# A change to a kernel

A Trainium2 kernel in raw Bass. Each change is traced through the code before it is run; then its result is given, and at the end why.

## The inputs

From the reference program:

~~~python
kernel_name = 'mk_adaln_ffn_d2_seqx_r8_8e58f4'
~~~

The reference program's inputs, by name, type and shape:

~~~text
x: float32 [4, 256, 256]
cond_2048: float32 [4, 256]
L0_cond_W_emb: float32 [256, 512]
L0_cond_b_emb: float32 [512]
L0_cond_g_norm: float32 [256]
L0_cond_W_qkv: float32 [256, 768]
L0_cond_g_q: float32 [16]
L0_cond_g_k: float32 [16]
L0_cond_W_out: float32 [256, 256]
L0_ffn_w1: float32 [1024, 256]
L0_ffn_b1: float32 [1024]
L0_ffn_w2: float32 [256, 1024]
L0_ffn_b2: float32 [256]
L1_cond_rms_weight: float32 [256]
L1_cond_Wk: float32 [256, 256]
L1_cond_Wo: float32 [256, 256]
L1_cond_ln_gamma: float32 [256]
L1_cond_ln_beta: float32 [256]
L1_ffn_W_syn: float32 [1024, 256]
L1_ffn_b_syn: float32 [1024]
L1_ffn_W_out: float32 [256, 1024]
L1_ffn_b_out: float32 [256]
L1_ffn_gamma: float32 [256]
L1_ffn_beta: float32 [256]
~~~

## The kernel

This version passes the check below. Parts that the changes do not touch are left out, as marked.

~~~python
from contextlib import ExitStack
import concourse.bass as bass
from concourse import mybir
F32 = mybir.dt.float32
BF16 = mybir.dt.bfloat16
FP16 = mybir.dt.float16
I32 = mybir.dt.int32
ALU = mybir.AluOpType
ACT = mybir.ActivationFunctionType
AX = mybir.AxisListType
P = 128
B, S, D = 4, 256, 256
T = B * S // P
TPB = S // P
KD = D // P
HEADS = 16
DH = D // HEADS
PAIRS = HEADS // 2
HID = 1024
FT = HID // P
# ... lines 21 to 34 left out
NCOLS = _lay(COLS, [("cond", KD * B), ("b_emb", 2 * KD), ("g_norm", KD), ("b1", FT), ("ln_gamma", KD),
                    ("ln_beta", KD)])
NROWS = _lay(ROWS, [("g_q", DH), ("g_k", DH), ("b2", D), ("b_out", D), ("gamma", D), ("beta", D),
                    ("ln_gamma", D), ("ln_beta", D), ("rms_w", D), ("query", D), ("b_syn", HID)])
NEWTON = (1.0, 0.8, 0.6, 0.4)
# ... lines 40 to 43 left out
def build(nc, x, cols, rows, w_emb, w_qkv, w_out, w1, w2, wk_t, wo_t, wsyn_t, wout_t, out):
    ctx = ExitStack()
    with ctx:
        def sb(name, shape, dt=F32):
            return ctx.enter_context(nc.sbuf_tensor(name, shape, dt))
        def sem(name):
            return ctx.enter_context(nc.semaphore(name))
        pairs = [ctx.enter_context(nc.psum_tensor(f"banks{2 * i}{2 * i + 1}", [P, 1024], F32)) for i in range(4)]
        def bank(i):
            return pairs[i // 2][:, (i % 2) * 512:(i % 2) * 512 + 512]
        ident = sb("ident", [P, P])
# ... lines 55 to 63 left out
        newton_c = sb("newton_c", [P, len(NEWTON)])
# ... lines 65 to 69 left out
        def r(name):
            return row[:, ROWS[name][0]:ROWS[name][1]]
# ... lines 72 to 75 left out
        w2s = sb("w2s", [P, KD, HID])
# ... lines 77 to 82 left out
        wsyn = sb("wsyn", [P, KD, HID])
        wfin = sb("wfin", [P, FT, D])
        tsyn = sb("tsyn", [P, KD, HID], FP16)
        tfin = wfin
        bsyn3 = w2s[0:96, 0, 0:HID // 2].bitcast(BF16)
        xs = sb("xs", [P, T, D])
        xr = sb("xr", [P, T, D])
        xnT = sb("xnT", [P, KD, B * S])
        early = sb("early", [P, 4, 2 * 2 * D])
        qkn = early[:, 0, :].rearrange("p (i a n) -> p i a n", i=2, a=2)
        sq = early[:, 1, :].rearrange("p (i n) -> p i n", i=2)
        qst = early[:, 2, :].bitcast(FP16).rearrange("p (i h s d) -> p i h s d", i=2, h=HEADS, s=4)
        kst = early[:, 3, :].bitcast(FP16).rearrange("p (i h s d) -> p i h s d", i=2, h=HEADS, s=4)
        stacks = sb("stacks", [P, 2, PAIRS, B * S], FP16)
        qT, kT = stacks[:, 0], stacks[:, 1]
        vaug = sb("vaug", [P, T, HEADS, 2 * DH])
# ... lines 99 to 107 left out
        x1 = xs
        xb2 = sb("xb2", [P, T, D])
        x1b = wsyn[:, :, :].rearrange("p k n -> p (k n)").rearrange("p (t d) -> p t d", t=T)
# ... lines 111 to 115 left out
        hT = probs[:, 2:4]
# ... lines 117 to 119 left out
        tmp = w2s[:, 1, :]
        fin, fin_g, x4, xh = [late[:, j].rearrange("p (i d) -> p i d", i=2) for j in range(4)]
# ... lines 122 to 127 left out
        gg = sb("gg", [P, DH])
# ... lines 129 to 131 left out
        ssq = sb("ssq", [P, 2, 2 * HEADS])
        msq = sb("msq", [P, 2, 2 * HEADS])
        rqk = sb("rqk", [P, 2, 2 * HEADS])
        rsum = sb("rsum", [P, 2, HEADS])
# ... lines 136 to 142 left out
        s2 = sb("s2", [P, KD])
        s2i = sb("s2i", [P, KD])
        sc1 = sb("sc1", [P, FT])
        diag = early[:, 1, 0:KD * P].rearrange("p (m n) -> p m n", m=KD)
# ... lines 147 to 149 left out
        wsum = sb("wsum", [P, 2])
# ... lines 151 to 156 left out
        sfin = sb("sfin", [P, 1])
# ... lines 158 to 181 left out
        na = sb("na", [P, T, len(NEWTON)])
        nb = sb("nb", [P, T, len(NEWTON)])
        nt = sb("nt", [P, T, len(NEWTON) + 1])
        ne = sb("ne", [P, T])
        signs = sb("signs", [P, T, len(NEWTON)])
# ... lines 187 to 201 left out
        (ld_col, ld_gain, ld_row, ld_emb, ld_qkv, ld_out, ld_w1, ld_w2, ld_wk, ld_wo, ld_syn, ld_fin) = [
# ... lines 203 to 205 left out
        pool_step = sem("pool_step")
# ... lines 207 to 227 left out
        k_hi = sem("k_hi")
        q_lo = sem("q_lo")
        k_lo = sem("k_lo")
        qT_ready = sem("qT_ready")
        kT_ready = sem("kT_ready")
# ... lines 233 to 246 left out
        w2_inv = sem("w2_inv")
# ... lines 248 to 252 left out
        w_summed = sem("w_summed")
# ... lines 254 to 258 left out
        diag_ready = sem("diag_ready")
# ... lines 260 to 275 left out
        x1_ready = sem("x1_ready")
# ... lines 277 to 292 left out
        xhat_ready = sem("xhat_ready")
        x2T_ready = sem("x2T_ready")
        x2T_moved = sem("x2T_moved")
# ... lines 296 to 301 stand in the diff
        z_relu = sem("z_relu")
        guess = [sem(f"guess{i}") for i in range(len(NEWTON) + 1)]
        counted = [sem(f"counted{i}") for i in range(len(NEWTON))]
# ... lines 305 to 311 left out
        x4_stats = sem("x4_stats")
# ... lines 313 to 319 left out
        steps = {"pool": 0, "dve": 0}
        def chain(eng, which, s, ins):
            steps[which] += 1
            ins.then_inc(s, 1)
            eng.wait_ge(s, steps[which])
        block = ctx.enter_context(nc.Block())
        @block.sync
        def _(sp):
            sp.dma_start(col[:, :], cols).then_inc(ld_col, 16)
            for b in range(B):
                sp.dma_start(xs[:, TPB * b:TPB * b + TPB, :],
                             x[S * b:S * b + S, :].rearrange("(t p) d -> p t d", p=P)).then_inc(ld_x[b], 16)
                if b == 0:
                    sp.dma_start(wemb[:, :, :], w_emb.rearrange("(k p) n -> p k n", p=P)).then_inc(ld_emb, 16)
                    sp.dma_start(row[:, 0:2 * DH], rows[:, 0:2 * DH].broadcast_to([P, 2 * DH])).then_inc(ld_gain, 16)
                    sp.dma_start(wqkv[:, :, :], w_qkv.rearrange("(k p) n -> p k n", p=P)).then_inc(ld_qkv, 16)
            sp.dma_start(row[:, 2 * DH:NROWS], rows[:, 2 * DH:NROWS].broadcast_to([P, NROWS - 2 * DH])).then_inc(ld_row, 16)
            for dst, src, s in ((w1s, w1, ld_w1), (wout, w_out, ld_out), (w2s, w2, ld_w2), (wsyn, wsyn_t, ld_syn),
                                (wfin, wout_t, ld_fin), (wk, wk_t, ld_wk), (wo, wo_t, ld_wo)):
# ... lines 339 to 345 left out
        def _(pool):
            def step(ins):
                chain(pool, "pool", pool_step, ins)
            def rstd(out_, mean_sq, sums, scale, eps):
                step(pool.tensor_scalar(mean_sq, sums, scale, eps, ALU.mult, ALU.add))
                return pool.tensor_tensor(out_, mean_sq, neg_half[0:out_.shape[0], 0:out_.shape[1]], ALU.pow)
            step(pool.memset(ident[:, :], 0.0))
            pool.affine_select(out=ident[:, :], in_=ident[:, :], compare_op=ALU.not_equal, fill=1.0, base=0,
# ... lines 354 to 365 left out
            for j, f in enumerate(NEWTON):
# ... lines 367 to 370 left out
            pool.memset(vaug[:, :, :, DH:2 * DH], 1.0).then_inc(consts, 3)
            pool.wait_ge(gg_ready, 1)
            pool.tensor_copy(ggt[:, :].rearrange("p (h d) -> p h d", h=HEADS),
                             gg[:, :].unsqueeze(1).broadcast_to([P, HEADS, DH])).then_inc(ggt_ready, 1)
            pool.wait_ge(ggt_ready, 1)
            for t in range(T):
                i = t % 2
                pool.wait_ge(qk_normed, t + 1)
                pool.tensor_tensor(qkn[:, i, 1, :], qkn[:, i, 1, :], ggt[:, :], ALU.mult).then_inc(k_gained, 1)
                pool.wait_ge(k_gained, t + 1)
                if t >= 2:
                    pool.wait_ge(kT_ready, t - 1)
# ... lines 383 to 395 stand in the diff
            for t in range(T):
                pool.tensor_tensor(xb2[:, t, :], xs[:, t, :], r("b2"), ALU.add).then_inc(xb2_ready, 1)
            pool.wait_ge(syn_inv, 1)
            step(pool.tensor_scalar(bs, r("b_syn"), ssyn_inv[:, 0:1], 1.0, ALU.mult, ALU.mult))
            for j in range(3):
                step(pool.tensor_scalar(bsyn3[32 * j:32 * j + 32, :], bs[32 * j:32 * j + 32, :], 1.0, 1.0, ALU.mult,
                                        ALU.mult))
                if j < 2:
                    step(pool.tensor_scalar(bsb, bs, 1.0, 1.0, ALU.mult, ALU.mult))
                    step(pool.tensor_tensor(bs, bs, bsb, ALU.subtract))
            pool.tensor_tensor(lnbo, r("ln_beta"), r("b_out"), ALU.add).then_inc(bsyn_ready, 1)
# ... lines 407 to 410 left out
            for f in POOL_F:
                step(pool.tensor_scalar(hid[:, f, :], hid[:, f, :], sx_inv[:, 1:2], ROUND, ALU.mult, ALU.add))
                pool.tensor_scalar(hq[:, f, :], hid[:, f, :], 1.0, -ROUND, ALU.mult, ALU.add).then_inc(hq_pool, 1)
# ... lines 414 to 428 stand in the diff
                                   ALU.mult).then_inc(x2_hi, 1)
            def ln1(b):
# ... lines 431 to 433 left out
            def guess0(t):
                pool.wait_ge(z_relu, t + 1)
                pool.tensor_scalar(nt[:, t, 0:1], zsum[:, t:t + 1], -START, 0.0, ALU.mult, ALU.add).then_inc(guess[0], 1)
                step(pool.tensor_scalar(na[:, t, :], newton_c[:, :], zsum[:, t:t + 1], 1.0, ALU.mult, ALU.mult))
                pool.tensor_scalar(nb[:, t, :], na[:, t, :], float(HID - 2 * AIM), 0.0, ALU.mult, ALU.add)
            def newton(i, t):
                pool.wait_ge(counted[i], t + 1)
                step(pool.tensor_scalar(ne[:, t:t + 1], signs[:, t, i:i + 1], na[:, t, i:i + 1], nb[:, t, i:i + 1],
                                        ALU.mult, ALU.add))
                ins = pool.tensor_tensor(nt[:, t, i + 1:i + 2], nt[:, t, i:i + 1], ne[:, t:t + 1], ALU.add)
                if i + 1 < len(NEWTON):
                    ins.then_inc(guess[i + 1], 1)
                else:
                    step(ins)
                    pool.tensor_scalar(tpos[:, t:t + 1], nt[:, t, i + 1:i + 2], -1.0, 0.0, ALU.mult,
                                       ALU.add).then_inc(guess[i + 1], 1)
            def final_rstd(t):
                pool.wait_ge(x4_stats, t + 1)
                rstd(rs2[:, t:t + 1], ve2[:, t:t + 1], mv2[:, t, 1:2], 1.0, 1e-5).then_inc(x4_rstd, 1)
            def final(t):
                pool.wait_ge(x4_hat, t + 1)
                step(pool.tensor_tensor(fin_g[:, t % 2, :], xh[:, t % 2, :], r("gamma"), ALU.mult))
                if t >= 2:
                    pool.wait_ge(stored[t % 2], 16 * (t // 2))
                pool.tensor_tensor(fin[:, t % 2, :], fin_g[:, t % 2, :], x1b[:, t, :], ALU.add).then_inc(fin_ready, 1)
            for b in range(B):
                ln1(b)
# ... lines 461 to 484 stand in the diff
                act.wait_ge(xT_ready, b + 1)
                for k in range(KD):
                    nc.scalar.activation(xnT[:, k, S * b:S * b + S], bank(0)[:, S * k:S * k + S], ACT.Identity,
                                         bias=mod_b[:, k, b:b + 1], scale=mod_a[:, k, b:b + 1]).then_inc(xT_moved, 1)
# ... lines 489 to 497 left out
            def rms_qk(t):
                act.wait_ge(qk_summed, t + 1)
                nc.scalar.activation(msq[:, t % 2, :], ssq[:, t % 2, :], ACT.Sqrt, bias=eps_qk[:, 0:1],
                                     scale=1.0 / (DH * QK_SCALE ** 2)).then_inc(qk_rms, 1)
            act.wait_ge(consts, 2)
            for b in range(B):
# ... lines 504 to 510 stand in the diff
                    if t >= 2:
                        act.wait_ge(qk_summed, t - 1)
                    nc.scalar.activation(sq[:, i, :], bank(1 + i), ACT.Square).then_inc(qk_squared, 1)
                    act.wait_ge(v_ready, t + 1)
# ... lines 515 to 523 stand in the diff
                    if t >= 3:
                        act.wait_ge(qT_ready, t - 2)
# ... lines 526 to 534 stand in the diff
            for u in range(B * PAIRS):
                act.wait_ge(s_ready, u + 1)
                if u >= 4:
                    act.wait_ge(pv_done, (u - 4) // 2 + 1)
                nc.scalar.activation(probs[:, u % 4, :], pairs[u % 2][:, :], ACT.Exp, bias=nbound[:, 0:1],
                                     scale=DH ** -0.5 / QK_SCALE ** 2).then_inc(exp_done, 1)
# ... lines 541 to 558 left out
            def evac_x2T(b):
# ... lines 560 to 562 left out
                for k in range(KD):
                    nc.scalar.activation(x2f[:, b % 2, k, :], bank(6)[:, S * k:S * k + S], ACT.Identity,
                                         bias=col[:, COLS["ln_beta"][0] + k:COLS["ln_beta"][0] + k + 1],
                                         scale=col[:, COLS["ln_gamma"][0] + k:COLS["ln_gamma"][0] + k + 1]
                                         ).then_inc(x2T_moved, 1)
            counts = []
            def relu(t):
                act.wait_ge(z_ready, t + 1)
                if t >= 4:
                    act.wait_ge(hid_ready, t - 3)
                nc.scalar.activation(zp[:, t % 4, :], pairs[t % 2][:, :], ACT.Relu,
                                     accum_out=zsum[:, t:t + 1]).then_inc(z_relu, 1)
            def count(i, t):
                act.wait_ge(guess[i], t + 1)
                if len(counts) >= 2:
                    act.wait_ge(*counts[-2])
                counts.append((counted[i], t + 1))
                nc.scalar.activation(junk[len(counts) % 2], zp[:, t % 4, :], ACT.Sign, bias=nt[:, t, i:i + 1],
                                     accum_out=signs[:, t, i:i + 1]).then_inc(counted[i], 1)
            def move_hT(t):
                act.wait_ge(hT_ready, t + 1)
                if t >= 2:
                    act.wait_ge(out_ready, t - 1)
                nc.scalar.activation(hT[:, t % 2, 0:512], bank(4), ACT.Copy).then_inc(hT_act, 1)
# ... lines 587 to 608 stand in the diff
                chain(dve, "dve", dve_step, ins)
            dve.wait_ge(consts, 1)
            dve.tensor_copy(ident_h[:, :], ident[:, :]).then_inc(casts, 1)
            for b in range(B):
# ... lines 613 to 615 left out
                for t in range(TPB * b, TPB * b + TPB):
                    dve.tensor_scalar(xr[:, t, :], xs[:, t, :], rx[:, t:t + 1], None, ALU.mult).then_inc(x_scaled, 1)
                if b == 0:
                    dve.wait_ge(ld_col, 16)
                    step(dve.tensor_scalar(bemb1[:, :], col[:, COLS["b_emb"][0]:COLS["b_emb"][0] + KD], 1.0, None, ALU.add))
                    dve.wait_ge(cond_ready, 1)
                    for k in range(KD):
                        dve.tensor_scalar(mod_a[:, k, :], bank(7)[:, B * k:B * k + B], bemb1[:, k:k + 1],
                                          col[:, COLS["g_norm"][0] + k:COLS["g_norm"][0] + k + 1], ALU.add, ALU.mult)
                        bk = COLS["b_emb"][0] + KD + k
                        ins = dve.tensor_scalar(mod_b[:, k, :], bank(7)[:, B * (KD + k):B * (KD + k) + B],
                                                col[:, bk:bk + 1], None, ALU.add)
# ... lines 628 to 631 left out
                    step(dve.tensor_reduce(ggmax[:, :], gg[:, :], AX.X, ALU.max, apply_absolute_value=True))
                    dve.tensor_scalar(nbound[:, :], ggmax[:, :], -(float(DH) ** 0.5), None, ALU.mult).then_inc(gg_ready, 1)
            def move_qT(t):
                dve.wait_ge(qT_ready, t + 1)
                dve.tensor_copy(qT[:, :, P * t:P * t + P],
                                bank(5).bitcast(FP16).rearrange("p (a n) -> p a n", a=PAIRS)).then_inc(qT_moved, 1)
            def split_low(t):
                i = t % 2
                dve.wait_ge(q_hi, t + 1)
# ... lines 641 to 660 stand in the diff
                    dve.wait_ge(qk_rms, t + 1)
                    dve.reciprocal(rqk[:, i, :], msq[:, i, :]).then_inc(qk_rstd, 1)
                    dve.wait_ge(qk_rstd, t + 1)
                    if t >= 2:
                        dve.wait_ge(q_lo, t - 1)
                        dve.wait_ge(k_lo, t - 1)
                    dve.tensor_tensor(qkn[:, i, :, :].rearrange("p a (h d) -> p (a h) d", d=DH),
                                      bank(1 + i).rearrange("p (h d) -> p h d", d=DH),
                                      rqk[:, i, :].unsqueeze(2).broadcast_to([P, 2 * HEADS, DH]),
                                      ALU.mult).then_inc(qk_normed, 1)
            def scales(w, ld, s, s_inv, ready):
                dve.wait_ge(ld, 16)
                step(dve.tensor_reduce(s[:, :], w[:, :, :], AX.X, ALU.max, apply_absolute_value=True))
                step(dve.tensor_scalar(s[:, :], s[:, :], 1.0 / QMAX, 1e-8, ALU.mult, ALU.max))
                dve.reciprocal(s_inv[:, :], s[:, :]).then_inc(ready, 1)
# ... lines 676 to 686 stand in the diff
                step(dve.tensor_scalar(wsc[:, :], wtot[:, :], 1.0 / (HID * D), None, ALU.mult))
                step(dve.tensor_scalar(th[:, :], wsc[:, :], 1e-8, 0.5, ALU.add, ALU.mult))
                step(dve.tensor_scalar(nth[:, :], th[:, :], -1.0, None, ALU.mult))
                step(dve.tensor_scalar(ssyn[:, :], wsc[:, 0:1], 1e-30, None, ALU.max))
                dve.reciprocal(ssyn_inv[:, :], ssyn[:, :]).then_inc(syn_inv, 1)
                dve.tensor_tensor(sfin[:, :], ssyn[:, :], wsc[:, 1:2], ALU.mult)
            def ternary(w, q, i):
                flat_w = w[:, :, :].rearrange("p a n -> p (a n)")
                flat_q = q[:, :, :].rearrange("p a n -> p (a n)")
                minus = w1s[:, :, :].rearrange("p f d -> p (f d)")
                step(dve.tensor_scalar(minus, flat_w, nth[:, i:i + 1], None, ALU.is_lt))
                dve.scalar_tensor_tensor(out=flat_q, in0=flat_w, scalar=th[:, i:i + 1], in1=minus, op0=ALU.is_gt,
                                         op1=ALU.subtract).then_inc(tern_ready, 1)
            def out_weights():
                dve.wait_ge(ld_out, 16)
                for k in range(KD):
                    ins = dve.tensor_tensor(wout[:, k, P * k:P * k + P], wout[:, k, P * k:P * k + P], ident[:, :], ALU.add)
                ins.then_inc(wout_ready, 1)
            def move_o(q):
                dve.wait_ge(pv_done, 2 * q + 2)
                if q >= 2:
                    dve.wait_ge(ot_ready, TPB * (q // 2))
                dve.tensor_copy(oT[:, q % 2, :], bank(4 + q % 2)).then_inc(o_moved, 1)
            def norm_o(t):
                i = t % TPB
                dve.wait_ge(ot_ready, t + 1)
                if t >= TPB:
                    dve.wait_ge(oTn_ready, t // TPB)
                view = bank(6 + i).rearrange("p (h d) -> p h d", h=HEADS)
                step(dve.reciprocal(rsum[:, i, :], view[:, :, DH]))
                dve.tensor_tensor(otm[:, i, :].rearrange("p (h d) -> p h d", h=HEADS), view[:, :, 0:DH],
                                  rsum[:, i, :].unsqueeze(2).broadcast_to([P, HEADS, DH]), ALU.mult).then_inc(o_normed, 1)
# ... lines 719 to 723 left out
            def move_y(b):
                dve.wait_ge(y_ready, b + 1)
                dve.tensor_reduce(ymax[:, b:b + 1], bank(7), AX.X, ALU.max, apply_absolute_value=True)
                dve.tensor_copy(yT[:, :, S * b:S * b + S],
                                bank(7).rearrange("p (m n) -> p m n", m=KD)).then_inc(y_moved, 1)
            def move_wT(i):
                dve.wait_ge(wT_ready, i + 1)
                src = bank(6).bitcast(FP16)
                if i < KD:
                    dve.tensor_copy(w1qT[:, i, :], src).then_inc(wT_moved, 1)
# ... lines 734 to 764 stand in the diff
                dve.tensor_reduce(amax1[0:1, n:n + 1], bank(4 - 4 * n)[0:1, 0:P], AX.X, ALU.max).then_inc(am_one, 1)
                dve.wait_ge(am_all, n + 1)
# ... lines 767 to 771 left out
            step(dve.tensor_scalar(yT[:, 0, :], yT[:, 0, :], sx_inv[:, 0:1], ROUND, ALU.mult, ALU.add))
            dve.tensor_scalar(yq[:, 0, :], yT[:, 0, :], -ROUND, None, ALU.add).then_inc(yq_ready, 1)
            dve.wait_ge(y_scaled, 1)
            dve.tensor_scalar(yq[:, 1, :], tmp[:, :], -ROUND, None, ALU.add).then_inc(yq_ready, 1)
# ... lines 776 to 778 left out
            for f in range(FT):
                dve.wait_ge(gelu_done, f + 1)
                ins = dve.tensor_reduce(gmax[:, f:f + 1], hid[:, f, :], AX.X, ALU.max, apply_absolute_value=True)
# ... lines 782 to 786 left out
            for f in range(FT):
# ... lines 788 to 792 left out
                else:
                    step(dve.tensor_scalar(hid[:, f, :], hid[:, f, :], sx_inv[:, 1:2], ROUND, ALU.mult, ALU.add))
                dve.tensor_scalar(hq[:, f, :], hid[:, f, :], -ROUND, None, ALU.add).then_inc(hq_dve, 1)
            step(dve.tensor_scalar(scale2[:, :], s2row[:, :], sx[:, 1:2], None, ALU.mult))
            for t in range(T):
                dve.wait_ge(f2_ready, t // TPB + 1)
                dve.tensor_tensor(xr[:, t, :], bank(4 + t // TPB)[:, D * (t % TPB):D * (t % TPB) + D], scale2[:, :],
# ... lines 800 to 808 left out
            steps["dve"] += 1
            dve.wait_ge(dve_step, steps["dve"])
# ... lines 811 to 814 left out
            step(dve.tensor_reduce(smax[:, :], srow, AX.X, ALU.max))
            dve.tensor_tensor(sdif[:, :, :], srow, smax[:, :].unsqueeze(2).broadcast_to([1, B, BLK]),
                              ALU.subtract).then_inc(score_dif, 1)
            dve.wait_ge(score_exp, 1)
            step(dve.tensor_reduce(ssum[:, :], sexp[:, :, :], AX.X, ALU.add))
            step(dve.reciprocal(srec[:, :], ssum[:, :]))
            dve.tensor_tensor(attn[:, :, :], sexp[:, :, :], srec[:, :].unsqueeze(2).broadcast_to([1, B, BLK]),
# ... lines 822 to 827 left out
            dve.tensor_reduce(att[:, :, :].rearrange("p k b -> p (k b)"),
                              prod[:, :, :, :].rearrange("p k b n -> p (k b) n"), AX.X, ALU.add).then_inc(att_ready, 1)
            def ln1_stats(b):
                dve.wait_ge(pr_ready, 2 * (b // 2) + 2)
                for t in range(TPB * b, TPB * b + TPB):
                    step(dve.tensor_tensor(xr[:, t, :], x1[:, t, :], pairs[2][:, D * b:D * b + D], ALU.add))
                    step(dve.bn_stats(st1[:, t, :], xr[:, t, :]))
                    dve.bn_aggr(mv1[:, t, :], st1[:, t, :]).then_inc(ln_stats, 1)
            def ln1_hat(b):
                dve.wait_ge(ln_rstd, b + 1)
                for t in range(TPB * b, TPB * b + TPB):
                    dve.tensor_scalar(xr[:, t, :], xr[:, t, :], mv1[:, t, 0:1], rs1[:, t:t + 1], ALU.subtract,
                                      ALU.mult).then_inc(xhat_ready, 1)
            def x2_low(b):
                dve.wait_ge(x2_hi, b + 1)
                dve.tensor_tensor(x2l[:, :, S * b:S * b + S], x2f[:, b % 2, :, :], x2h[:, :, S * b:S * b + S],
                                  ALU.subtract).then_inc(x2_lo, 1)
# ... lines 845 to 851 left out
            def threshold(t):
                z = zp[:, t % 4, :]
                dve.wait_ge(guess[len(NEWTON)], t + 1)
                dve.tensor_scalar(junk_v, z, tpos[:, t:t + 1], None, ALU.is_ge, ALU.add,
# ... lines 856 to 858 left out
                steps["dve"] += 1
                dve.wait_ge(dve_step, steps["dve"])
                dve.tensor_scalar(rank[:, t:t + 1], cnt[:, t:t + 1], -1.0, float(TOPK), ALU.mult, ALU.add)
# ... lines 862 to 867 left out
            def any_row(b):
                dve.wait_ge(found_sum, b + 1)
                step(dve.tensor_reduce(worst[0:1, b:b + 1], bank(6)[0:1, TPB * b:TPB * b + TPB], AX.X, ALU.min))
                step(dve.tensor_scalar(flag[0:1, b:b + 1], worst[0:1, b:b + 1], P - 0.5, None, ALU.is_lt))
                missing = dve.value_load(flag[0:1, b:b + 1], min_val=0, max_val=1)
                with dve.If(missing):
                    for t in range(TPB * b, TPB * b + TPB):
                        dve.tensor_copy(below, zp[:, t % 4, :])
                        dve.drain()
                        with dve.Fori(0, FLAT_ROUNDS - 1):
                            dve.max(m8[:, t, :], below)
                            dve.drain()
                            dve.match_replace(below, m8[:, t, :], below, 0.0)
                            dve.drain()
                        dve.max(m8[:, t, :], below)
                        dve.drain()
                        last = TOPK - 8 * (FLAT_ROUNDS - 1) - 1
                        dve.tensor_copy(thresh[:, t:t + 1], m8[:, t, last:last + 1])
                        dve.drain()
            def keep(t):
                z = zp[:, t % 4, :]
                if t >= 2:
                    dve.wait_ge(hT_ready, t - 1)
                dve.scalar_tensor_tensor(out=hidden[:, t % 2, :], in0=z, scalar=thresh[:, t:t + 1], in1=z,
                                         op0=ALU.is_ge, op1=ALU.mult).then_inc(hid_ready, 1)
            def move_hT(t):
                dve.wait_ge(hT_ready, t + 1)
                if t >= 2:
                    dve.wait_ge(out_ready, t - 1)
                dve.tensor_copy(hT[:, t % 2, 512:1024], bank(5)).then_inc(hT_dve, 1)
# ... lines 898 to 904 stand in the diff
            def last_hat(t):
                dve.wait_ge(x4_rstd, t + 1)
                if t >= 2:
# ... lines 908 to 925 stand in the diff
            pe.wait_ge(ld_col, 16)
            for m in range(2 * KD):
                for k in range(KD):
# ... lines 929 to 931 left out
            def transpose_x(b):
# ... lines 933 to 935 left out
                for k in range(KD):
                    for i in range(TPB):
                        ins = nc.tensor.transpose(bank(0)[:, S * k + P * i:S * k + P * i + P],
                                                  xr[:, TPB * b + i, P * k:P * k + P], ident[:, :])
# ... lines 940 to 954 left out
            def transpose_qk(t):
                i = t % 2
                for st, low, moved, ready, bk in ((qst, q_lo, qT_moved, qT_ready, 5), (kst, k_lo, kT_moved, kT_ready, 6)):
                    pe.wait_ge(low, t + 1)
                    if t >= 1:
                        pe.wait_ge(moved, t)
                    dst = bank(bk).bitcast(FP16)
                    for a in range(PAIRS):
                        ins = nc.tensor.transpose(dst[:, P * a:P * a + P],
                                                  st[:, i, 2 * a:2 * a + 2, :, :].rearrange("p h s d -> p (h s d)"),
                                                  ident_h[:, :])
                    ins.then_inc(ready, 1)
            pe.wait_ge(consts, 1)
# ... lines 968 to 980 stand in the diff
                pe.wait_ge(kT_moved, TPB * (b + 1))
                if u >= 2:
                    pe.wait_ge(exp_done, u - 1)
                for h in range(2):
                    rows_ = slice(64 * h, 64 * h + 64)
                    for k in range(TPB):
                        at = 512 * h + S * k
                        ins = nc.tensor.matmul(pairs[u % 2][:, at:at + S],
                                               kT[rows_, a, S * b + P * k:S * b + P * k + P],
# ... lines 990 to 1006 left out
            def tokens_first(b):
# ... lines 1008 to 1013 left out
                for i in range(TPB):
                    for g in range(4):
                        ins = nc.tensor.transpose(bank(6 + i)[:, P * g:P * g + P],
                                                  oT[:, g // 2, S * (g % 2) + P * i:S * (g % 2) + P * i + P], ident[:, :])
                    ins.then_inc(ot_ready, 1)
            def features_first(b):
                pe.wait_ge(o_normed, TPB * (b + 1))
                for k in range(KD):
                    for i in range(TPB):
                        ins = nc.tensor.transpose(bank(6)[:, S * k + P * i:S * k + P * i + P],
                                                  otm[:, i, P * k:P * k + P], ident[:, :])
# ... lines 1025 to 1059 left out
            pe.wait_ge(diag_ready, 1)
            for m in range(KD):
                ins = nc.tensor.matmul(bank(5)[:, P * m:P * m + P], ones[:, :], diag[:, m, :], start=True, stop=True)
            ins.then_inc(s2row_ready, 1)
            def spread_max(n):
                bk = bank(4 - 4 * n)
                pe.wait_ge(am_col, n + 1)
                nc.tensor.transpose(bk[0:1, 0:P], amax[:, n:n + 1], ident[:, :]).then_inc(am_row, 1)
# ... lines 1068 to 1097 left out
            for t in range(T):
                pe.wait_ge(x1_ready, t + 1)
                for k in range(KD):
                    at = B * BLK * k + P // BLK_TOKENS * t
                    ins = nc.tensor.matmul(bank(0)[:, at:at + P // BLK_TOKENS], x1[:, t, P * k:P * k + P],
# ... lines 1103 to 1110 left out
            nc.tensor.matmul(bank(2)[0:1, 0:B * BLK], score[:, :], ident[0:B * BLK, 0:B * BLK], start=True,
# ... lines 1112 to 1117 left out
            for b in range(B):
                for k in range(KD):
                    ins = nc.tensor.matmul(pairs[2][:, D * b:D * b + D], att[:, k, b:b + 1].broadcast_to([P, P]),
                                           wo[:, k, :], start=(k == 0), stop=(k == KD - 1))
                ins.then_inc(pr_ready, 1)
            def transpose_x2(b):
                pe.wait_ge(xhat_ready, TPB * (b + 1))
                if b >= 1:
                    pe.wait_ge(x2T_moved, KD * b)
                for k in range(KD):
                    for i in range(TPB):
                        ins = nc.tensor.transpose(bank(6)[:, S * k + P * i:S * k + P * i + P],
                                                  xr[:, TPB * b + i, P * k:P * k + P], ident[:, :])
                ins.then_inc(x2T_ready, 1)
            def synapse(t):
                pe.wait_ge(x2_lo, t // TPB + 1)
                if t >= 2:
                    pe.wait_ge(z_relu, t - 1)
                for n in range(2):
                    cols_ = slice(512 * n, 512 * n + 512)
                    nc.tensor.matmul(pairs[t % 2][:, cols_], sel3[:, :], bsyn3[:, cols_], start=True, stop=False)
                    for k in range(KD):
                        for part in (x2h, x2l):
                            ins = nc.tensor.matmul(pairs[t % 2][:, cols_], part[:, k, P * t:P * t + P], tsyn[:, k, cols_],
                                                   start=False, stop=(k == KD - 1 and part is x2l))
                ins.then_inc(z_ready, 1)
            def sum_found(b):
                pe.wait_ge(thresh_found, TPB * (b + 1))
                pe.wait_ge(x2T_moved, KD * B)
                nc.tensor.matmul(bank(6)[0:1, TPB * b:TPB * b + TPB], ones[:, 0:1], found[:, TPB * b:TPB * b + TPB],
                                 start=True, stop=True).then_inc(found_sum, 1)
            def transpose_hidden(t):
                pe.wait_ge(hid_ready, t + 1)
                if t == 0:
                    pe.wait_ge(ln_stats, T)
                else:
                    pe.wait_ge(hT_act, t)
                    pe.wait_ge(hT_dve, t)
                for f in range(FT):
                    ins = nc.tensor.transpose(pairs[2][:, P * f:P * f + P], hidden[:, t % 2, P * f:P * f + P], ident[:, :])
                ins.then_inc(hT_ready, 1)
# ... lines 1159 to 1185 stand in the diff
    from concourse import mybir as _mybir
    from concourse.bass_utils import run_bass_kernel_spmd as _run
# ... lines 1188 to 1213 left out
~~~

## The check

Each version is built for the chip and then run in the instruction-level simulator with its race detector on. The run must end, and the outputs must be finite and agree with the reference within bounds. A version can fail by a data race, a semaphore race, a deadlock, NaN or inf, wrong values, a read of memory that it has not written, or a refusal by the build. The simulator fills memory that was never written with NaN and refuses most reads of bytes that still belong to an earlier tile.

## Change 1, to the kernel above

~~~diff
--- before.py
+++ after.py
@@ -296,6 +296,7 @@
         x2_hi = sem("x2_hi")
         x2_lo = sem("x2_lo")
         lnbo_ready = sem("lnbo_ready")
+        x2g_ready = sem("x2g_ready")
         x2b_ready = sem("x2b_ready")
         x1b_ready = sem("x1b_ready")
         z_ready = sem("z_ready")
@@ -383,13 +384,18 @@
                 pool.tensor_scalar(kst[:, i, :, 0::2, :],
                                    qkn[:, i, 1, :].rearrange("p (h d) -> p h d", h=HEADS).unsqueeze(2)
                                    .broadcast_to([P, HEADS, 2, DH]), 1.0, 1.0, ALU.mult, ALU.mult).then_inc(k_hi, 1)
+                pool.wait_ge(k_hi, t + 1)
+                pool.tensor_tensor(kst[:, i, :, 1::2, :],
+                                   qkn[:, i, 1, :].rearrange("p (h d) -> p h d", h=HEADS).unsqueeze(2)
+                                   .broadcast_to([P, HEADS, 2, DH]), kst[:, i, :, 0::2, :],
+                                   ALU.subtract).then_inc(k_lo, 1)
             pool.wait_ge(w1_inv, 1)
             pool.tensor_tensor(w1s[:, :, :], w1s[:, :, :], s1i[:, :].unsqueeze(2).broadcast_to([P, FT, D]),
                                ALU.mult).then_inc(w1_scaled, 1)
             pool.wait_ge(w2_inv, 1)
             pool.tensor_tensor(w2s[:, :, :], w2s[:, :, :], s2i[:, :].unsqueeze(2).broadcast_to([P, KD, HID]),
                                ALU.mult).then_inc(w2_scaled, 1)
-            pool.wait_ge(w_summed, 1)
+            pool.wait_ge(w_summed, 2)
             pool.partition_all_reduce(wtot[:, :], wsum[:, :], P, bass.bass_isa.ReduceOp.add).then_inc(w_total, 1)
             pool.wait_ge(ld_x[B - 1], 16)
             pool.wait_ge(ld_row, 16)
@@ -414,15 +420,17 @@
             for t in range(T):
                 pool.wait_ge(f2_scaled, t + 1)
                 pool.tensor_tensor(x1[:, t, :], xr[:, t, :], xb2[:, t, :], ALU.add).then_inc(x1_ready, 1)
+            for t in range(T):
+                pool.wait_ge(x1_ready, t + 1)
+                pool.tensor_tensor(x1b[:, t, :], x1[:, t, :], r("beta"), ALU.add).then_inc(x1b_ready, 1)
             pool.wait_ge(keys_sq, 1)
             rstd(rk[:, :], kms[:, :], kss[:, :], 1.0 / D, 1e-6).then_inc(keys_rstd, 1)
+            def x2_gain(t):
+                pool.wait_ge(xhat_ready, t + 1)
+                pool.tensor_tensor(xb2[:, t, :], xr[:, t, :], r("ln_gamma"), ALU.mult).then_inc(x2g_ready, 1)
             def x2_bias(t):
-                pool.wait_ge(xhat_ready, t + 1)
-                pool.tensor_tensor(xb2[:, t, :], xr[:, t, :], r("ln_gamma"), ALU.mult).then_inc(pool_step, 1)
-                steps["pool"] += 1
-                pool.wait_ge(pool_step, steps["pool"])
+                pool.wait_ge(x2g_ready, t + 1)
                 pool.tensor_tensor(xb2[:, t, :], xb2[:, t, :], lnbo, ALU.add).then_inc(x2b_ready, 1)
-                pool.tensor_tensor(x1b[:, t, :], x1[:, t, :], r("beta"), ALU.add).then_inc(x1b_ready, 1)
             def x2_split(b):
                 pool.wait_ge(x2T_moved, KD * (b + 1))
                 pool.tensor_scalar(x2h[:, :, S * b:S * b + S], x2f[:, b % 2, :, :], 1.0, 1.0, ALU.mult,
@@ -461,24 +469,26 @@
                 if b >= 1:
                     x2_split(b - 1)
             pool.wait_ge(lnbo_ready, 1)
-            for i in range(T + 5):
-                if i < T:
-                    guess0(i)
-                if 0 <= i - 1 < T:
-                    newton(0, i - 1)
-                if 0 <= i - 2 < T:
-                    newton(2, i - 2)
-                if 0 <= i - 1 < T:
-                    newton(1, i - 1)
-                if 0 <= i - 2 < T:
-                    newton(3, i - 2)
-                if i == 0:
+            for b in range(B + 2):
+                one, two = TPB * b, TPB * b + 1
+                if b < B:
+                    guess0(one)
+                    guess0(two)
+                if b == 0:
                     x2_split(B - 1)
-                if i < T:
-                    x2_bias(i)
-                if 0 <= i - 5 < T:
-                    final_rstd(i - 5)
-                    final(i - 5)
+                for i in range(len(NEWTON)):
+                    if b < B:
+                        newton(i, one)
+                    if 1 <= b <= B and i < TPB:
+                        x2_gain(TPB * (b - 1) + i)
+                    if b < B:
+                        newton(i, two)
+                    if 1 <= b <= B and i < TPB:
+                        x2_bias(TPB * (b - 1) + i)
+                if b >= 2:
+                    for t in range(TPB * (b - 2), TPB * (b - 1)):
+                        final_rstd(t)
+                        final(t)
         @block.scalar
         def _(act):
             def evac_xT(b):
@@ -504,7 +514,7 @@
                 rms_x(b)
             act.wait_ge(mod_ready, 1)
             evac_xT(0)
-            for t in range(T + 2):
+            for t in range(T + 3):
                 i = t % 2
                 if t < T:
                     act.wait_ge(qk_ready, t + 1)
@@ -515,9 +525,6 @@
                     nc.scalar.activation(vaug[:, t, :, 0:DH],
                                          bank(3 + i)[:, 0:D].rearrange("p (h d) -> p h d", h=HEADS),
                                          ACT.Copy).then_inc(v_moved, 1)
-                    rms_qk(t)
-                    if i == 0 and t // TPB + 1 < B:
-                        evac_xT(t // TPB + 1)
                 if 1 <= t <= T:
                     j = (t - 1) % 2
                     act.wait_ge(qk_normed, t)
@@ -526,9 +533,13 @@
                     nc.scalar.activation(qst[:, j, :, 0:2, :],
                                          qkn[:, j, 0, :].rearrange("p (h d) -> p h d", h=HEADS).unsqueeze(2)
                                          .broadcast_to([P, HEADS, 2, DH]), ACT.Copy).then_inc(q_hi, 1)
-                if 2 <= t:
-                    act.wait_ge(kT_ready, t - 1)
-                    nc.scalar.activation(kT[:, :, P * (t - 2):P * (t - 1)],
+                if t < T:
+                    rms_qk(t)
+                    if i == 0 and t // TPB + 1 < B:
+                        evac_xT(t // TPB + 1)
+                if 3 <= t:
+                    act.wait_ge(kT_ready, t - 2)
+                    nc.scalar.activation(kT[:, :, P * (t - 3):P * (t - 2)],
                                          bank(6).bitcast(FP16).rearrange("p (a n) -> p a n", a=PAIRS),
                                          ACT.Copy).then_inc(kT_moved, 1)
             act.wait_ge(gg_ready, 2)
@@ -587,22 +598,19 @@
             evac_x2T(0)
             evac_x2T(1)
             act.wait_ge(z_ready, 1)
-            for i in range(T + 5):
-                if i < T:
-                    relu(i)
-                if i == 0:
+            for b in range(B + 2):
+                if b < B:
+                    relu(TPB * b)
+                    relu(TPB * b + 1)
+                if b == 0:
                     evac_x2T(2)
                     evac_x2T(3)
-                if 0 <= i - 1 < T:
-                    count(0, i - 1)
-                if 0 <= i - 2 < T:
-                    count(2, i - 2)
-                if 0 <= i - 1 < T:
-                    count(1, i - 1)
-                if 0 <= i - 2 < T:
-                    count(3, i - 2)
-                if 0 <= i - 4 < T:
-                    move_hT(i - 4)
+                for i in range(len(NEWTON)):
+                    if b < B:
+                        count(i, TPB * b)
+                        count(i, TPB * b + 1)
+                    if b >= 2 and i < TPB:
+                        move_hT(TPB * (b - 2) + i)
         @block.vector
         def _(dve):
             def step(ins):
@@ -641,20 +649,16 @@
                 dve.tensor_tensor(qst[:, i, :, 2:4, :],
                                   qkn[:, i, 0, :].rearrange("p (h d) -> p h d", h=HEADS).unsqueeze(2)
                                   .broadcast_to([P, HEADS, 2, DH]), qst[:, i, :, 0:2, :], ALU.subtract).then_inc(q_lo, 1)
-                dve.wait_ge(k_hi, t + 1)
-                dve.tensor_tensor(kst[:, i, :, 1::2, :],
-                                  qkn[:, i, 1, :].rearrange("p (h d) -> p h d", h=HEADS).unsqueeze(2)
-                                  .broadcast_to([P, HEADS, 2, DH]), kst[:, i, :, 0::2, :], ALU.subtract).then_inc(k_lo, 1)
-            for t in range(T + 2):
+            for t in range(T + 3):
                 i = t % 2
+                if 3 <= t:
+                    move_qT(t - 3)
                 if t < T:
                     dve.wait_ge(qk_squared, t + 1)
                     if t >= 2:
                         dve.wait_ge(qk_rms, t - 1)
                     dve.tensor_reduce(ssq[:, i, :], sq[:, i, :].rearrange("p (h d) -> p h d", d=DH), AX.X,
                                       ALU.add).then_inc(qk_summed, 1)
-                if 2 <= t:
-                    move_qT(t - 2)
                 if 1 <= t <= T:
                     split_low(t - 1)
                 if t < T:
@@ -676,11 +680,9 @@
             def quantise(w, q, scaled):
                 dve.wait_ge(scaled, 1)
                 dve.tensor_scalar(q[:, :, :], w[:, :, :], ROUND, -ROUND, ALU.add, ALU.add).then_inc(w_quant, 1)
-            def weight_sums():
-                dve.wait_ge(ld_syn, 16)
-                dve.tensor_reduce(wsum[:, 0:1], wsyn[:, :, :], AX.XY, ALU.add, apply_absolute_value=True)
-                dve.wait_ge(ld_fin, 16)
-                dve.tensor_reduce(wsum[:, 1:2], wfin[:, :, :], AX.XY, ALU.add,
+            def weight_sum(i, w, ld):
+                dve.wait_ge(ld, 16)
+                dve.tensor_reduce(wsum[:, i:i + 1], w[:, :, :], AX.XY, ALU.add,
                                   apply_absolute_value=True).then_inc(w_summed, 1)
             def ternary_scales():
                 dve.wait_ge(w_total, 1)
@@ -734,31 +736,39 @@
                 else:
                     m = i - KD
                     dve.tensor_copy(w2qT[:, :, P * m:P * m + P], src.rearrange("p (f n) -> p f n", f=FT)).then_inc(wT_moved, 1)
+            def scale_diagonals():
+                for m in range(KD):
+                    ins = dve.tensor_scalar(diag[:, m, :], ident[:, :], s2[:, m:m + 1], None, ALU.mult)
+                ins.then_inc(diag_ready, 1)
             scales(w1s, ld_w1, s1, s1i, w1_inv)
             out_weights()
+            scales(w2s, ld_w2, s2, s2i, w2_inv)
+            move_o(0)
+            scale_diagonals()
+            move_o(1)
             for b in range(B):
-                move_o(2 * b)
+                norm_o(TPB * b)
+                norm_o(TPB * b + 1)
                 if b == 0:
                     quantise(w1s, w1q, w1_scaled)
-                    scales(w2s, ld_w2, s2, s2i, w2_inv)
                 if b == 1:
-                    weight_sums()
+                    weight_sum(0, wsyn, ld_syn)
                 if b == 2:
-                    ternary_scales()
                     ternary(wsyn, tsyn, 0)
-                if b == 3:
-                    ternary(wfin, tfin, 1)
-                move_o(2 * b + 1)
-                norm_o(TPB * b)
-                norm_o(TPB * b + 1)
                 move_oTn(b)
+                if b + 1 < B:
+                    move_o(2 * b + 2)
                 move_y(b)
                 move_wT(b)
                 if b == 0:
                     quantise(w2s, w2q, w2_scaled)
-                    for m in range(KD):
-                        ins = dve.tensor_scalar(diag[:, m, :], ident[:, :], s2[:, m:m + 1], None, ALU.mult)
-                    ins.then_inc(diag_ready, 1)
+                if b == 1:
+                    weight_sum(1, wfin, ld_fin)
+                    ternary_scales()
+                if b == 2:
+                    ternary(wfin, tfin, 1)
+                if b + 1 < B:
+                    move_o(2 * b + 3)
             def scale_from(src, n):
                 dve.tensor_reduce(amax[:, n:n + 1], src, AX.X, ALU.max).then_inc(am_col, 1)
                 dve.wait_ge(am_row, n + 1)
@@ -898,7 +908,7 @@
             def last_stats(t):
                 dve.wait_ge(out_ready, t + 1)
                 dve.wait_ge(x2b_ready, t + 1)
-                step(dve.scalar_tensor_tensor(out=x4[:, t % 2, :], in0=bank(7)[:, 0:D], scalar=sfin[:, 0:1],
+                step(dve.scalar_tensor_tensor(out=x4[:, t % 2, :], in0=bank(6 + t % 2)[:, 0:D], scalar=sfin[:, 0:1],
                                               in1=xb2[:, t, :], op0=ALU.mult, op1=ALU.add))
                 step(dve.bn_stats(st2[:, t, :], x4[:, t % 2, :]))
                 dve.bn_aggr(mv2[:, t, :], st2[:, t, :]).then_inc(x4_stats, 1)
@@ -908,18 +918,25 @@
                     dve.wait_ge(fin_ready, t - 1)
                 dve.tensor_scalar(xh[:, t % 2, :], x4[:, t % 2, :], mv2[:, t, 0:1], rs2[:, t:t + 1], ALU.subtract,
                                   ALU.mult).then_inc(x4_hat, 1)
-            for i in range(T + 4):
-                if i < T:
-                    threshold(i)
-                if 0 <= i - 2 < T:
-                    move_hT(i - 2)
-                if 0 <= i - 3 < T:
-                    last_stats(i - 3)
-                    last_hat(i - 3)
-                if i % TPB == TPB - 1 and i < T:
-                    any_row(i // TPB)
-                    for t in range(i - TPB + 1, i + 1):
-                        keep(t)
+            for b in range(1, B + 2):
+                found_now, late_a = b - 1 < B, TPB * (b - 2)
+                if found_now:
+                    threshold(TPB * (b - 1))
+                if b >= 2:
+                    move_hT(late_a)
+                if found_now:
+                    threshold(TPB * (b - 1) + 1)
+                if b >= 2:
+                    move_hT(late_a + 1)
+                    last_stats(late_a)
+                    last_hat(late_a)
+                if found_now:
+                    any_row(b - 1)
+                    keep(TPB * (b - 1))
+                    keep(TPB * (b - 1) + 1)
+                if b >= 2:
+                    last_stats(late_a + 1)
+                    last_hat(late_a + 1)
         @block.tensor
         def _(pe):
             pe.wait_ge(ld_emb, 16)
@@ -968,13 +985,13 @@
             transpose_x(0)
             pe.wait_ge(ld_qkv, 16)
             pe.wait_ge(casts, 1)
-            for t in range(T + 1):
+            for t in range(T + 2):
                 if t < T and t % TPB == 0 and t // TPB + 1 < B:
                     transpose_x(t // TPB + 1)
                 if t < T:
                     project(t)
-                if t >= 1:
-                    transpose_qk(t - 1)
+                if t >= 2:
+                    transpose_qk(t - 2)
             def scores(u):
                 b, a = u // PAIRS, u % PAIRS
                 pe.wait_ge(qT_moved, TPB * (b + 1))
@@ -1159,27 +1176,33 @@
             def last_product(t):
                 pe.wait_ge(hT_act, t + 1)
                 pe.wait_ge(hT_dve, t + 1)
-                if t >= 1:
-                    pe.wait_ge(x4_stats, t)
+                if t >= 2:
+                    pe.wait_ge(x4_stats, t - 1)
                 for f in range(FT):
-                    ins = nc.tensor.matmul(bank(7)[:, 0:D], hT[:, t % 2, P * f:P * f + P], tfin[:, f, :],
+                    ins = nc.tensor.matmul(bank(6 + t % 2)[:, 0:D], hT[:, t % 2, P * f:P * f + P], tfin[:, f, :],
                                            start=(f == 0), stop=(f == FT - 1))
                 ins.then_inc(out_ready, 1)
             pe.wait_ge(tern_ready, 2)
             pe.wait_ge(bsyn_ready, 1)
             transpose_x2(0)
             transpose_x2(1)
-            for i in range(T + 4):
-                if i < T:
-                    synapse(i)
-                if i == 0:
-                    transpose_x2(2)
-                    transpose_x2(3)
-                if 0 <= i - 3 < T and (i - 3) % TPB == TPB - 1:
-                    sum_found((i - 3) // TPB)
-                if 0 <= i - 4 < T:
-                    transpose_hidden(i - 4)
-                    last_product(i - 4)
+            synapse(0)
+            transpose_x2(2)
+            transpose_x2(3)
+            synapse(1)
+            for b in range(B + 2):
+                if b + 1 < B:
+                    synapse(TPB * (b + 1))
+                if b >= 2:
+                    transpose_hidden(TPB * (b - 2))
+                if b + 1 < B:
+                    synapse(TPB * (b + 1) + 1)
+                if b >= 2:
+                    transpose_hidden(TPB * (b - 2) + 1)
+                    last_product(TPB * (b - 2))
+                    last_product(TPB * (b - 2) + 1)
+                if 1 <= b <= B:
+                    sum_found(b - 1)
 def kernel(**inputs):
     import numpy as _np
     import concourse.bacc as _bacc
~~~

### Trace

1. The diff, in order:
   - New semaphore `x2g_ready`.
   - Pool takes over `kst[..., 1::2]` and `k_lo`. It waits `w_summed` 2 instead of 1. The `x1b` adds move up behind `x1_ready`. `x2_bias` splits into `x2_gain` and `x2_bias`. The tail loop runs by batch.
   - ACT: the projection loop grows to T+3, `rms_qk`/`evac_xT` move behind `q_hi`, and the `kT` copy lags 3. The tail (`relu`, `count`, `move_hT`) runs by batch.
   - DVE: the k split is removed, `move_qT` lags 3, and `weight_sum(i, w, ld)` increments each time. `scale_diagonals` and `scales(w2s)` come early, `move_o` is reordered, `last_stats` reads `bank(6 + t % 2)`, and the tail runs by batch.
   - PE: `transpose_qk` lags 2, `last_product` writes `bank(6 + t % 2)` with wait `x4_stats` t-1, and the tail runs by batch with `sum_found(b - 1)` last.

2. Does the Pool split read or overwrite too early? `pool.wait_ge(k_hi, t + 1)` orders its own write of slots 0::2. Slots 1::2 of tile t-2 were read by PE, and `kT_ready` t-1 precedes at t>=2. DVE rewrites `qkn[i]` only after `k_lo` t-1. Operands are SBUF only, with shape [P,16,2,16] on all three, the form DVE had. The Trainium skill's GPSIMD page warns of stale reads between Pool instructions on other cores' partitions. Here the partitions are the same and a wait exists. Closed.

3. Do the projection loops lock up?
   - PE t=2: `project(2)`, then `transpose_qk(0)` with `q_lo` 1 (DVE t=1) and `k_lo` 1.
   - PE t=5: `transpose_qk(3)` needs `qT_moved` 3, which is DVE t=5's first act `move_qT(2)`, fed by `qT_ready` 3 from PE t=4. `kT_moved` 3 is the last act of ACT t=5. It needs `qk_normed` 5 (DVE t=4) and `qk_summed` 6, which DVE gives before `split_low(4)`.
   - Last: PE t=9 transposes tile 7, and ACT and DVE at t=10 copy it.
   - ACT `q_hi` at t writes slot (t-1)%2, last read for tile t-3, and `qT_ready` t-2 covers it.
   - `msq[i]` is rewritten only after `qk_normed` t, so the reciprocal of t-2 is past.

   No cycle on the printed lines.

4. Weight sums: two increments and wait 2. `wsum[:, 0:1]` now has its own completion counted. `ternary_scales` at b=1 waits `w_total`; Pool reaches the reduce after `w1_inv` and `w2_inv`, both given before the loop, so no cycle. `ternary(wsyn, ...)` uses `w1s` as scratch after `quantise(w1s, ...)` at b=0. `bsyn3` in `w2s` is written after `syn_inv` (b=1), later than `quantise(w2s, ...)` (b=0). Closed.

5. `diag` lies on `sq`. Its last reader is DVE's own reduce for t=7, which also followed ACT's last Square. `s2` is stepped before `scale_diagonals`. Closed.

6. Attention order: `move_o(2b+2)` now stands before `move_y(b)`. It needs `pv_done` 4b+6, and `ot_ready` 2(b+1), which `norm_o` has already seen. Whether PE demands `y_moved` or `wT_moved` before those pv units lies in lines left out, so this point remains open.

7. `x1b` is a view of `wsyn`. It is written after `x1_ready`, hence after `f2_scaled`, which DVE issues after both ternary passes. The Trainium skill's PSUM page states that the VectorE queue is strict FIFO, and the stepped operations between close the read. `x1_ready` t+1 covers Pool's own write of `x1`. `x2_bias` waits `x2g_ready` for its own gain. Closed as printed.

8. Does the tail lock up?
   - ACT b=2: `relu(4)` needs `hid_ready` 1 from `keep(0)` at DVE b=1, which needs `found_sum` 1 from PE b=1's `sum_found(0)`, which needs `thresh_found` 2. PE's `synapse(4)`, earlier in b=1, needs `z_relu` 3, and ACT b=1 gives it.
   - DVE b=2: `last_hat(0)` needs `x4_rstd` 1. Pool gives this after `newton(3, 5)`, which needs ACT counts for tiles 4 and 5. Between those stands `move_hT(1)`, needing `hT_ready` 2, and so `hT_dve` 1, given earlier in DVE b=2.
   - `final_rstd(1)` needs `last_stats(1)`, after `any_row(1)`; PE gives `found_sum` 2 once `thresh_found` is 4.

   It runs through.

9. Bank 6 now carries two things: the even products and the row count. `bank(6)[0:1, TPB * b:TPB * b + TPB]` lies in columns 0:8, inside the product's columns 0:256. First direction: does `last_product(0)` overwrite a count unread by `any_row(0)`? `keep(0)` follows `any_row(0)`, and `transpose_hidden(0)` waits `hid_ready` 1. Ordered.

10. Other direction: can the count overwrite a product unread by DVE?
    - PE, b=2: `last_product(0)` into bank 6 (`out_ready` 1), then `last_product(1)` into bank 7, then `sum_found(1)`. The latter writes `bank(6)[0:1, 2:4]` after `pe.wait_ge(thresh_found, 4)` and `pe.wait_ge(x2T_moved, KD * B)`.
    - DVE, b=2: `threshold(2)`, `move_hT(0)`, `threshold(3)`, `move_hT(1)`, `last_stats(0)`, `last_hat(0)`, `any_row(1)`.
    - The `thresh_found` increment is not printed. `any_row`, `keep`, `move_hT`, `last_stats` and `last_hat` contain none, and `any_row(1)` itself waits for `found_sum` 2. The fourth count must therefore come from the `threshold` calls, which end before `last_stats(0)`.

11. Does some other wait of PE cover the read? `last_product(1)` waits `hT_act` 2 and `hT_dve` 2: DVE's `move_hT(1)` is issued before `last_stats(0)`, and ACT's `move_hT(1)` does not wait for `last_stats(0)`. `x4_stats` is waited only for `t >= 2`. So nothing PE has passed implies that `in0=bank(6 + t % 2)[:, 0:D]` was read for t=0. At b=3, `last_product(3)` waits `x4_stats` 2, while `sum_found(2)` needs tile 2's read, which is statistic 3. Unordered again. At b=4, tile 4 meets `sum_found(3)` the same way. At b=5 there is no `sum_found`.

12. Earlier, every product sat in bank 7, apart from the count. Now a TensorE write and a VectorE read of bank 6, partition 0, columns 2:4 have no order. The Trainium skill's PSUM page calls any such simultaneous access to one bank and quadrant a collision, and the bytes overlap as well. If the write lands first, token row 0 of tile 0 gets counts instead of product values; if the accesses overlap, it is a collision.

13. Remaining places: bank 7 is used only by odd products, rewritten after `x4_stats` t-1. `zp[:, t % 4]` is rewritten after `hid_ready` t-3. `hT` slot t%2 is guarded by `out_ready` t-1. These hold.

14. Ranking: the unordered pair `sum_found(1)` and `last_stats(0)` on bank 6 exists on every schedule, whatever the timing. Wrong values would be only its consequence. The attention order of step 6 is an open possibility of a hang. The forecast is a data race on PSUM bank 6.

Verdict before the run: it fails with a data race (chance of passing: 5 in 100).

### Result

The version deadlocked.

~~~text
DeadlockException: Deadlock detected!
simulate(): machine quiescent with 40 timeline(s) still parked — deadlock:
  core 0 I-1408: parked on SemWait { wait: SyncWait { sync_type: semaphore, id: 208, ant_name: Some("x2_hi"), wait_mode: sem_ge_imm, wait_value: Some(3), wait_reg: None }, receive_overhead_ns: 7 }
  core 0 I-2762: parked on SemWait { wait: SyncWait { sync_type: semaphore, id: 207, ant_name: Some("x2T_moved"), wait_mode: sem_ge_imm, wait_value: Some(6), wait_reg: None }, receive_overhead_ns: 29 }
[cut]
~~~

## Trying a fix

The message, cut after two of 40 timelines, shows `x2_hi` 3 (`x2_low(2)`) and `x2T_moved` 6, awaited by both Pool's `x2_split(2)` and PE's `transpose_x2(3)`. ACT's moved `relu(TPB * b + 1)` starts the cycle: `relu(1)` needs `z_ready` 2 from `synapse(1)`, behind `transpose_x2(3)`, which needs increments 5 and 6 from `evac_x2T(2)`, behind `relu(1)`. Both evacuations must precede `relu(1)`; moving it on ACT keeps PE's new order. The message does not show steps 10 to 12's race, which comes later: `sum_found(b)` overwrites bank 6 columns of tile 2(b-1). It must wait for `x4_stats` TPB * (b - 1) + 1. Waiting in `sum_found` keeps both product banks; the same wait serves b = 1, 2 and 3.

~~~diff
--- before.py
+++ after.py
@@ -602,8 +602,9 @@
                 if b < B:
                     relu(TPB * b)
-                    relu(TPB * b + 1)
                 if b == 0:
                     evac_x2T(2)
                     evac_x2T(3)
+                if b < B:
+                    relu(TPB * b + 1)
                 for i in range(len(NEWTON)):
                     if b < B:
@@ -1162,4 +1163,6 @@
                 pe.wait_ge(thresh_found, TPB * (b + 1))
                 pe.wait_ge(x2T_moved, KD * B)
+                if b >= 1:
+                    pe.wait_ge(x4_stats, TPB * (b - 1) + 1)
                 nc.tensor.matmul(bank(6)[0:1, TPB * b:TPB * b + TPB], ones[:, 0:1], found[:, TPB * b:TPB * b + TPB],
                                  start=True, stop=True).then_inc(found_sum, 1)
~~~

After `relu(0)`, ACT can supply `x2T_moved` 6 and 8, so PE passes `transpose_x2(3)` and reaches `synapse(1)`. The new wait closes no cycle: DVE runs `last_stats(2 * (b - 1))` before `any_row(b)`, and its `out_ready` and `x2b_ready` come from work that needs no `found_sum` b+1. Its count covers the even product read. The remaining risk is an overlap in left-out buffer views, which the deadlock may have hidden; it weighs less than the two closed orders. Chance of passing: 82 in 100.

The patched version passed the check.

The run confirms the two hunks together; neither was tested alone, and the patched version was not run on a chip. The patch cures the cycle and orders the bank 6 accesses. It gives up the adjacent `relu(0)` and `relu(1)` on ACT, and `sum_found` may no longer run ahead of DVE's read. "Both evacuations must precede `relu(1)`" is false: on the printed lines `evac_x2T(2)` is enough. The waits at the head of `evac_x2T` and the increment of `thresh_found` stand in lines left out, so the try rests on them as inferred. Moving `synapse(1)` before `transpose_x2(2)` on PE would also break the cycle.

## Why change 1 failed

The deciding rule is in the code: each engine's stream passes its waits in program order, and this cycle between ACT and PE holds at any timing. A chip would hang as well (not run). Before the change PE already had `synapse(1)` after the transposes, but ACT ran `relu(1)` after both evacuations.

The bank 6 pair rests on a second rule. A PE write that follows a DVE read of the same PSUM bank and quadrant needs a wait that implies the read is finished. Separate product and count banks gave that protection before.

The trace in hindsight. Step 8 went wrong. It asked whether the tail locks up, walked ACT, PE and DVE at b = 1 and b = 2, and closed with "It runs through". The first trip and the PE prologue were never walked beside each other.

Step 14 rightly found the bank 6 pair unordered, but its forecast of a data race was wrong. The deadlock stops the run before `sum_found(1)` and `last_stats(0)`, so that race is never reached. The reasoning in steps 10 and 11 still fits the code. The patched version adds a wait whose counts 1, 3 and 5 for b = 1, 2 and 3 cover exactly the reads named there. It therefore lacks this second fault, which no run shows by itself.

To carry over. When a change reorders one engine's work, lay its first trip and prologue, as well as the steady trips, beside the partner engine's order and check every semaphore passed in both directions.
